# A change to a kernel

A Trainium2 kernel in raw Bass. Each change is traced through the code before it is run; then its result is given, and at the end why.

## The inputs

The reference program's inputs, by name, type and shape:

~~~text
L0_attn_x: float32 [4, 1024, 256]
L0_attn_Wq_down: float32 [256, 1024]
L0_attn_Wk_down: float32 [256, 1024]
L0_attn_Wv_down: float32 [256, 1024]
L0_attn_Wq_up_c: float32 [64, 8]
L0_attn_Wq_up_e: float32 [64, 8]
L0_attn_Wk_up_c: float32 [64, 8]
L0_attn_Wk_up_e: float32 [64, 8]
L0_attn_Wv_up: float32 [64, 16]
L0_attn_Wc: float32 [256, 256]
L0_ffn_router_w: float32 [8, 256]
L0_ffn_router_b: float32 [8]
L0_ffn_temperature: float32 [1]
L0_ffn_wg: float32 [8, 256, 512]
L0_ffn_wp: float32 [8, 256, 512]
L0_ffn_wo: float32 [8, 512, 256]
~~~

## The kernel

This version passes the check below. Parts that the changes do not touch are left out, as marked.

~~~python
import numpy as np
import concourse.bass as bass
from concourse import mybir
from contextlib import ExitStack
from collections import defaultdict
B, T, C, H, L, DH = 4, 1024, 256, 16, 64, 16
N = B * T
E, FF = 8, 512
NU = 16
GB = ((0, 1, 2), (3,))
GI = tuple(len(g) * T // 128 for g in GB)
HT = tuple(2 * n + E - 1 for n in GI)
HM = max(HT)
TILES = [(hf, i) for hf in range(2) for i in range(HT[hf])]
# ... lines 15 to 27 stand in the diff
    def add(self, *item):
        self.order.append(item)
    def job(self, *key):
        while self.held[self.turn % 3]:
            self.turn += 1
        k = self.turn % 3
        self.turn += 1
# ... lines 35 to 40 stand in the diff
        self.mark("act_x" if who == "A" else "dve_x", "f", *key)
class Lane:
    def __init__(self, most=1000):
        self.items, self.most = [], most
    def add(self, key, gen, weight, begin, end):
        self.items.append([key, gen, weight, begin, end, 0.0])
# ... lines 47 to 57 left out
    def finish(self, key):
        while any(it[0] == key for it in self.items):
            try:
                next(self.items[0][1])
            except StopIteration:
# ... lines 63 to 69 stand in the diff
                add("fold", i, a)
                job("fold", i, a)
                emptied("A", "fold", i, a)
# ... lines 73 to 84 left out
    def project(u):
        for ph in range(4):
# ... lines 87 to 121 stand in the diff
        yield 0.6
    def rstd(key):
        mark("rs", "rs", *key)
        add("rs0", *key)
# ... lines 126 to 143 stand in the diff
        add("el", b)
# ... lines 145 to 157 left out
        for part in "jklmnopq":
# ... lines 159 to 170 left out
    def clear_rows():
        for hf in range(2):
# ... lines 173 to 200 stand in the diff
            add("ot", u, q)
            job("ot", u, q)
            emptied("D", "ot", u, q)
# ... lines 204 to 210 left out
    U = 4608
    lanes = [Lane(1), Lane(), Lane(1), Lane(1), Lane()]
    lanes[4].add(("z", 0), clear_rows(), sum(HT), U * 1, U * 11)
    lanes[3].add(("r", 0), after(route(0)), 57, U * 13.07, U * 14.785)
    for u in range(NU):
# ... lines 216 to 222 stand in the diff
            lanes[2].add(("e", u // 4 - 1), batch_end(u // 4 - 1), 14, U * u + 1503, U * u + (2.0 if u < 12 else 0.674) * U)
    base = 0
    def spread(cols):
        for lane in lanes:
            lane.upto(base + cols)
# ... lines 228 to 233 left out
    for u in range(NU):
# ... lines 235 to 241 left out
        if u == 13:
            lanes[4].finish(("z", 0))
            lanes[2].finish(("e", 2))
        lanes[0].finish(("p", u + 2))
# ... lines 246 to 252 stand in the diff
        i0 = 8 * GB[hf][0]
# ... lines 254 to 274 left out
    early, late = rest(), combine(0, (24,))
# ... lines 276 to 325 left out
    def wait_ge(self, sem, value):
        if self.past.get(sem.name, 0) < value:
            self.past[sem.name] = value
            self.e.wait_ge(sem, value)
def program(nc, x, xT, wdT, wup_q, wup_k, wup_v, wc, cst, rope, rwT, rb, temp, wg, wp, wo, xs0, xs1, ys0, ys1, out):
    f32, f32r, bf, i32 = mybir.dt.float32, mybir.dt.float32r, mybir.dt.bfloat16, mybir.dt.int32
    ALU = mybir.AluOpType
    ACT = mybir.ActivationFunctionType
    AX = mybir.AxisListType.X
    NEG = -3.0e38
    xs, ys = (xs0, xs1), (ys0, ys1)
    pl_ = plan()
    order, at = pl_.order, pl_.at
    ctx = ExitStack()
    with ctx:
        def sb(name, shape, dt=f32, c=ctx):
            return c.enter_context(nc.sbuf_tensor(name, shape, dt))
# ... lines 343 to 364 stand in the diff
        lg = sb("lg", [128, 32, E])
# ... lines 366 to 376 left out
        dgm = sb("dgm", [24, 24])
# ... lines 378 to 382 left out
        WC = sb("WC", [128, 2, C + E])
# ... lines 384 to 394 stand in the diff
        ctx.enter_context(att)
# ... lines 396 to 403 left out
        XT1 = xt_("XT1")
# ... lines 405 to 418 stand in the diff
        att.close()
        W = sb("W", [128, E * WSZ])
        WH, WL = sb("WH", [128, 3, 2 * FF]), sb("WL", [128, 3, 2 * FF])
        xg, xh, xl = sb("xg", [128, 3, C]), sb("xh", [128, 2, 2, 128]), sb("xl", [128, 2, 2, 128])
# ... lines 423 to 425 left out
        def bank(*key):
            return X[:, pl_.bank[key], :]
        def claim(q, *key):
            was = pl_.before[key]
# ... lines 430 to 435 stand in the diff
            return q, kb, off, 512 - off
        def bcast_e(v, n):
            return v.unsqueeze(2).to_broadcast([128, n, E])
        def route_views(hf):
            nb, ni, i0 = len(GB[hf]), GI[hf], 8 * GB[hf][0]
            l = lg[:, i0:i0 + ni, :]
            l4 = l.rearrange("p (b i) e -> p b i e", b=nb)
            R = [r[:, 0:ni, :] for r in rt]
            Q = [r[:, 0:ni] for r in rs]
            Z = [r[:, 0:E] for r in re_]
# ... lines 446 to 452 left out
        @block.sync
# ... lines 454 to 460 stand in the diff
                    e.dma_start(UP[64 * a:64 * a + 64, i, 16 * a:16 * a + 16], w).then_inc(d_w[i], 16)
                e.dma_start(WD[i][:, :, :], wdT[i].rearrange("(j p) c -> p j c", p=128)).then_inc(d_w[i], 16)
            e.dma_start(XT[0][:, :, :], xTv[:, :, 0:T]).then_inc(d_xt[0], 16)
            e.dma_start(RP[:, :, :], rope).then_inc(d_c, 16)
            e.dma_start(WC[:, :, 0:C], wc.rearrange("(k p) n -> p k n", p=128)).then_inc(d_c, 16)
            e.dma_start(RW[:, :, :], rwT.rearrange("(k p) n -> p k n", p=128)).then_inc(d_c, 16)
            e.dma_start(RBT[:, 0:E], rb.partition_broadcast(128)).then_inc(d_c, 16)
# ... lines 468 to 488 stand in the diff
                    for sl in range(3):
                        for which, src in ((0, qo[sl]), (1, ko[sl])):
                            for h in range(2):
                                e.dma_start(KQ[s][64 * h + 16 * sl:64 * h + 16 * sl + 16, which, :, :],
                                            src[64 * which + 32 * h:64 * which + 32 * h + 32, :]).then_inc(d_kq[s], 16)
                elif kind == "mt":
# ... lines 495 to 510 stand in the diff
                    q.wait_ge(pool_init, 1)
# ... lines 512 to 521 stand in the diff
                    for i in range(loaded, 20 if u == 14 else 24):
                        src, w = ((wg, FF), (wp, FF), (wo, C))[i % 3]
                        e.dma_start(W[:, i * 1024:i * 1024 + 1024].rearrange("p (k f) -> p k f", f=w),
                                    src[i // 3].rearrange("(k p) f -> p k f", p=128)).then_inc(d_fw, 16)
                    loaded = 20
                elif kind == "moe":
                    q.wait_ge(pe_pv, 192)
                    q.wait_ge(pe_x, at["x", "ot", 15, 1])
                elif kind == "fe":
                    j, = a
                    hf, i = TILES[j]
                    q.wait_ge(d_sc[hf], 32 * GI[hf])
# ... lines 534 to 541 left out
                elif kind == "co":
# ... lines 543 to 545 left out
                    else:
                        q.wait_ge(dve_co, at["co", n])
                    e.dma_start(out[n * 128:(n + 1) * 128, :], x1[:, n, :]).then_inc(d_o, 16)
            q.wait_ge(d_o, 16 * 32)
# ... lines 550 to 556 stand in the diff
                    b = claim(q, "fold", i, h)
# ... lines 558 to 588 left out
                elif kind == "pj":
                    u, ch, phase = a
# ... lines 591 to 621 stand in the diff
                    q.wait_ge(dve_mm, u + 1)
# ... lines 623 to 652 stand in the diff
                    u, h = a
                    b = claim(q, "ot", u, h)
                    q.wait_ge(act_o, 2 * u + h + 1)
                    for i in range(4):
                        t = e.transpose(b[:, i * 128:i * 128 + 128], ot[:, i * 128:i * 128 + 128], ident)
# ... lines 658 to 675 stand in the diff
                    nb, ni, i0, l, l4, R, Q, Z, Z2 = route_views(hf)
                    if step == "d":
                        b = claim(q, "r", hf, r, "d")
                        q.wait_ge(dve_z2, 3 * hf + r + 1)
                        e.transpose(b[0:nb * E, 0:128], Z2[0], ident).then_inc(pe_x, 1)
# ... lines 681 to 687 stand in the diff
                        e.matmul(b[:, 0:ni * E], ones, R[0].rearrange("p i e -> p (i e)"), start=True, stop=True).then_inc(pe_x, 1)
# ... lines 689 to 739 left out
        def _(e):
            q = Queue(e)
            e.preload_act_table_set("natural_log_exp_and_others")
            for kind, *a in order:
# ... lines 744 to 747 left out
                elif kind == "rw":
                    q.wait_ge(pe_x, at["x", "rw1"])
                    e.copy(WCT[:, :, :], bank("rw1").rearrange("p (a c) -> p a c", a=2)).then_inc(act_x, 1)
                elif kind == "pj":
# ... lines 752 to 785 stand in the diff
                    if u or h:
                        q.wait_ge(pe_x, at["x", "ot", u if h else u - 1, 1 - h])
# ... lines 788 to 799 stand in the diff
                    ve, r, tmp, nm = (lnr[i][:, 0:n] for i in range(4))
                    q.wait_ge(dve_ve, k)
                    e.activation(tmp, ve, ACT.Ln).then_inc(act_ln, 1)
                    q.wait_ge(act_ln, 2 * k - 1)
                    e.activation(r, tmp, ACT.Exp, scale=-0.5).then_inc(act_ln, 1)
                elif kind == "r":
                    hf, r, step = a
                    nb, ni, i0, l, l4, R, Q, Z, Z2 = route_views(hf)
# ... lines 808 to 856 left out
                elif kind == "co":
                    n, i = a
                    if i % 2:
                        q.wait_ge(dve_nm, 5 + (n >= 24))
                        e.activation(x1[:, n, :], x1[:, n, :], ACT.Identity, bias=lnr[3][:, i:i + 1],
                                     scale=lnr[1][:, i:i + 1]).then_inc(act_co, 1)
        @block.vector
        def _(e):
            q = Queue(e)
            chained = 0
            def link(t):
                nonlocal chained
                chained += 1
                t.then_inc(dve_c, 1)
# ... lines 871 to 881 left out
            e.memset(UP[:, :, :], 0.0).then_inc(dve_init, 1)
            e.memset(O[:, :], 0.0)
# ... lines 884 to 892 stand in the diff
                    b = bank("we", i)
                    q.wait_ge(pe_x, at["x", "we", i])
                    for ct in range(2):
                        src = b[:, ct * 256:ct * 256 + 256]
# ... lines 897 to 903 left out
                elif kind == "rw":
# ... lines 905 to 910 left out
                    e.tensor_copy(WC[:, :, C:C + E], bank("rw2")[:, 0:2 * E].rearrange("p (c e) -> p c e", c=2)).then_inc(dve_x, 1)
                    link(e.tensor_scalar(RBT[:, E:E + 1], RBT[:, E:E + 1], 0.1, None, ALU.max))
# ... lines 913 to 958 stand in the diff
                    b, g = u // 4, u % 4
                    q.wait_ge(pe_x, at["x", "ot", u, h])
                    if u or h:
                        q.wait_ge(dve_x, at["f", "ot", u if h else u - 1, 1 - h])
# ... lines 963 to 969 stand in the diff
                    b, n = a
                    z, d, p = x1[:, b * 8 + n, :], lg[:, b * 8 + n, :], n % 2
# ... lines 972 to 978 stand in the diff
                    linked()
                    link(e.bn_stats(st6[:, p, :], z))
                    linked()
                    link(e.bn_aggr(mv[:, n, :], st6[:, p, :]))
                elif kind == "rs0":
                    n = a[-1]
                    k = at["rs", *a]
                    ve = lnr[0][:, 0:n]
# ... lines 987 to 996 left out
                elif kind == "rs1":
                    n = a[-1]
                    k = at["rs", *a]
                    ve, r, tmp, nm = (lnr[i][:, 0:n] for i in range(4))
# ... lines 1001 to 1016 left out
                elif kind == "r":
                    hf, r, step = a
                    nb, ni, i0, l, l4, R, Q, Z, Z2 = route_views(hf)
# ... lines 1020 to 1171 left out
        def _(e):
# ... lines 1173 to 1176 left out
            e.iota(REV[:, :], pattern=[[-1, E]], base=E, channel_multiplier=0, allow_small_or_imprecise_dtypes=True).then_inc(pool_init, 1)
            for kind, *a in order:
                if kind == "pj":
# ... lines 1180 to 1192 stand in the diff
                    elif phase == 3:
                        q.wait_ge(act_part, at["h", u, ch])
                        e.tensor_tensor(pl[:, cs].bitcast(f32r), t1[:, ch, :], ph[:, cs], ALU.subtract).then_inc(pool_rope, 1)
                elif kind == "s":
# ... lines 1197 to 1204 stand in the diff
                    q.wait_ge(dve_nm, b + 1)
# ... lines 1206 to 1229 left out
                elif kind == "cw":
                    hf, = a
# ... lines 1232 to 1238 stand in the diff
                        q.wait_ge(dve_yg, n - 3)
# ... lines 1240 to 1244 left out
def kernel(**inputs):
    import concourse.bacc as bacc
    from concourse.bass_utils import run_bass_kernel_spmd
# ... lines 1248 to 1256 stand in the diff
    rope = np.zeros((16, 2, T), np.float32)
    rope[:8, 0] = 1.0
# ... lines 1259 to 1271 stand in the diff
    }
# ... lines 1273 to 1281 left out
~~~

## The check

Each version is built for the chip and then run in the instruction-level simulator with its race detector on. The run must end, and the outputs must be finite and agree with the reference within bounds. A version can fail by a data race, a semaphore race, a deadlock, NaN or inf, wrong values, a read of memory that it has not written, or a refusal by the build. The simulator fills memory that was never written with NaN and refuses most reads of bytes that still belong to an earlier tile. The race detector takes semaphore waits and drains, with what follows from them, as order. Queue order serves between TensorE's matmuls and transposes, except in the row-tile case below; on another engine it does not order a compute instruction's write after an earlier compute instruction's read, whatever the distance. It also counts as data races, when nothing orders them, two engines on one PSUM bank and 32-partition quadrant, reads included; two matmuls from different row tiles of one tiling mode into one bank and quadrant; and two Pool instructions in which different Q7 cores both read or both write the same 16 partitions, the cores being counted from each operand's start partition. A wait on an engine's compute instruction covers its earlier compute instructions. Most reads of SBUF or PSUM bytes last written under another tensor's name are refused, padding included.

## Change 1, to the kernel above

~~~diff
--- before.py
+++ after.py
@@ -15,13 +15,18 @@
 NT = len(TILES)
 WSZ = 2 * FF * 2 + 4 * C
 STEPS = [(q, kb) for q in range(2) for kb in range(4 * q + 4)]
-MAXES = [(p, qb, k0, min((qb + 1) * 128, k0 + 512)) for p in range(2) for qb in range(8)
-         for k0 in range(0, (qb + 1) * 128, 512)]
+ROWS = (0, 2, 4, 6, 1, 5, 3, 7)
+BANKS = (([(7, 0, 512, 0)], 28, 1), ([(7, 512, 1024, 0)], 29, 1), ([(6, 0, 512, 0)], 15, 1),
+         ([(4, 512, 640, 0), (6, 512, 896, 128)], 11, 4), ([(5, 0, 512, 0)], 23, 1),
+         ([(1, 0, 256, 0), (5, 512, 768, 256)], 18, 4), ([(4, 0, 512, 0)], 8, 1), ([(3, 0, 512, 0)], 24, 1),
+         ([(0, 0, 128, 0), (2, 0, 384, 128)], 3, 4))
+MAXES = [(p, *bank) for p in range(2) for bank in BANKS]
 EDGE = [n for n, (q, kb) in enumerate(STEPS) if kb >= 4 * q]
 class Plan:
     def __init__(self):
         self.order, self.at, self.count = [], {}, defaultdict(int)
         self.bank, self.before, self.left, self.held, self.turn = {}, {}, [None] * 3, [False] * 3, 0
+        self.score = {}
     def mark(self, sem, *key):
         self.count[sem] += 1
         self.at[key] = self.count[sem]
@@ -35,6 +40,8 @@
         self.held[k] = True
         self.bank[key], self.before[key] = k, self.left[k]
         self.mark("pe_x", "x", *key)
+    def sjob(self, *key):
+        self.score[key] = len(self.score)
     def emptied(self, who, *key):
         k = self.bank[key]
         self.held[k], self.left[k] = False, (who, *key)
@@ -63,7 +70,7 @@
                 self.items.pop(0)
 def plan():
     p = Plan()
-    add, mark, job, emptied = p.add, p.mark, p.job, p.emptied
+    add, mark, job, emptied, sjob = p.add, p.mark, p.job, p.emptied, p.sjob
     def fold():
         for i in range(3):
             for a in range(2):
@@ -87,35 +94,31 @@
             for ch in range(2):
                 add("pj", u, ch, ph)
                 if ph == 0:
-                    job("pj", u, ch)
-                    emptied("A", "pj", u, ch)
+                    sjob("pj", u, ch)
                     mark("pool_rope", "A", u, ch)
-                elif ph == 1:
-                    mark("dve_swap", "swap", u, ch)
                 elif ph == 2:
                     mark("pool_rope", "B", u, ch)
                     mark("pool_rope", "C", u, ch)
-                else:
+                elif ph == 3:
                     mark("act_part", "h", u, ch)
                     mark("pool_rope", "D", u, ch)
                 yield 1
         add("pd", u)
     def values(b):
-        for i in range(8):
+        for i in range(4):
             add("v", b, i)
-            job("v", b, i)
-            emptied("A", "v", b, i)
-            yield 0.5
+            sjob("v", b, i)
+            yield 1
     def maxima(u):
-        for n, (p, qb, k0, k1) in enumerate(MAXES):
+        for n in range(len(MAXES)):
             add("m", u, n)
             for a in range(2):
                 job("m", u, n, a)
             for a in range(2):
                 emptied("D", "m", u, n, a)
-            yield (k1 - k0) / 480 + 0.14
+            yield 1
         add("mm", u)
-        yield 1.159
+        yield 0.5
         add("mt", u)
         job("mt", u)
         emptied("D", "mt", u)
@@ -126,18 +129,22 @@
         yield 0.6
         add("rs1", *key)
     def batch_end(b):
-        for i in range(9):
-            if i < 8:
+        for i in range(5):
+            if i < 4:
                 add("et", b, i)
-                job("et", b, i)
-                emptied("A", "et", b, i)
-                yield 0.4
+                if b < B - 1:
+                    sjob("et", b, i)
+                else:
+                    job("et", b, i)
+                    emptied("A", "et", b, i)
+                yield 0.8
             if i == 0:
                 continue
-            add("ep", b, i - 1)
-            job("ep", b, i - 1)
-            emptied("D", "ep", b, i - 1)
-            yield 1.0
+            for n in (2 * i - 2, 2 * i - 1):
+                add("ep", b, n)
+                job("ep", b, n)
+                emptied("D", "ep", b, n)
+                yield 1.0
         yield from rstd(("e", b, 8))
         add("en", b)
         yield 1.5
@@ -173,28 +180,28 @@
             for h in range(HT[hf]):
                 add("z", hf, h)
                 yield 1
-    pending = []
+    pending, late = [], []
+    def values_product():
+        u, n = late.pop(0)
+        add("pv", u, n)
+        q, kb = STEPS[n]
+        if kb == 4 * q + 3:
+            add("oc", u, q)
+            pending.append((u, q))
     def attend(u, spread):
-        cols, late = 0, None
-        def pv(n):
-            add("pv", u, n)
-            q, kb = STEPS[n]
-            if kb == 4 * q + 3:
-                add("oc", u, q)
-                pending.append((u, q))
+        cols = 0
         for n, (q, kb) in enumerate(STEPS):
             w = 512 - max(0, kb * 128 - q * 512)
             for pr in range(2):
                 add("s", u, n, pr)
+                sjob("s", u, n, pr)
                 spread(cols + (0.35, 0.484)[pr] * w)
             turn_out()
-            if late is not None:
-                pv(late)
+            if len(late) == 2:
+                values_product()
             cols += w
-            late = n
+            late.append((u, n))
             spread(cols)
-        pv(late)
-        spread(4608)
     def turn_out():
         while pending:
             u, q = pending.pop(0)
@@ -216,7 +223,7 @@
         if u + 2 < NU:
             lanes[0].add(("p", u + 2), project(u + 2), 8, U * u - 1785 * (u > 0), U * u + 3214)
         if u + 1 < NU:
-            lanes[1].add(("m", u + 1), maxima(u + 1), 27, U * u - 300 * (u > 0), U * (u + 1) - 300)
+            lanes[1].add(("m", u + 1), maxima(u + 1), 19.1, U * u - 900 * (u > 0), U * (u + 1) - 900)
         if u % 4 == 2 and u // 4 + 1 < B:
             lanes[2].add(("v", u // 4 + 1), values(u // 4 + 1), 4, U * u, U * u + 4000)
         if u % 4 == 0 and u:
@@ -246,7 +253,9 @@
         lanes[1].finish(("m", u + 1))
         if u % 4 == 3:
             lanes[2].finish(("v", b + 1))
-    turn_out()
+    while late:
+        values_product()
+        turn_out()
     lanes[3].finish(("r", 0))
     add("moe")
     def combine(hf, groups):
@@ -343,22 +352,22 @@
         def sem(name):
             return ctx.enter_context(nc.semaphore(name))
         pe_x, pe_s, pe_pv, pe_up = (sem(n) for n in ("pe_x", "pe_s", "pe_pv", "pe_up"))
-        act_x, act_p, act_o, act_part, act_fn, act_ln, act_w, act_relu, act_ca, act_co, act_xh = (
-            sem("act_" + n) for n in ("x", "p", "o", "part", "fn", "ln", "w", "relu", "ca", "co", "xh"))
-        dve_x, dve_swap, dve_mm, dve_mb, dve_init, dve_we, dve_c, dve_ve, dve_nm, dve_lg, dve_fn, dve_z2, dve_mask, dve_pos, dve_wgt, dve_eid, dve_co, dve_yg, dve_wl, dve_h = (
-            sem("dve_" + n) for n in ("x", "swap", "mm", "mb", "init", "we", "c", "ve", "nm", "lg", "fn", "z2", "mask", "pos",
+        act_x, act_s, act_o, act_part, act_fn, act_ln, act_w, act_relu, act_ca, act_co, act_xh = (
+            sem("act_" + n) for n in ("x", "s", "o", "part", "fn", "ln", "w", "relu", "ca", "co", "xh"))
+        dve_x, dve_mm, dve_init, dve_we, dve_c, dve_ve, dve_nm, dve_lg, dve_fn, dve_z2, dve_mask, dve_pos, dve_wgt, dve_eid, dve_co, dve_yg, dve_wl, dve_h = (
+            sem("dve_" + n) for n in ("x", "mm", "init", "we", "c", "ve", "nm", "lg", "fn", "z2", "mask", "pos",
                                       "wgt", "eid", "co", "yg", "wl", "h"))
         pool_rope, pool_init, pool_nrm, pool_wl, pool_tri = (sem("pool_" + n) for n in ("rope", "init", "nrm", "wl", "tri"))
         d_cst, d_c, d_x, d_z, d_fw, d_o = (sem("d_" + n) for n in ("cst", "c", "x", "z", "fw", "o"))
         d_w, d_kq, d_m, d_g, d_one = ([sem(f"d_{n}{i}") for i in range(3)] for n in ("w", "kq", "m", "g", "one"))
-        d_xt, d_sc = ([sem(f"d_{n}{i}") for i in range(2)] for n in ("xt", "sc"))
+        d_xt, d_sc, d_sw = ([sem(f"d_{n}{i}") for i in range(2)] for n in ("xt", "sc", "sw"))
         d_y = [[sem(f"d_y{hf}{i}") for i in range(2)] for hf in range(2)]
         d_cb = [sem(f"d_cb{i}") for i in range(4)]
         S = [ctx.enter_context(nc.psum_tensor(f"S{i}", [128, 2, 512], f32)) for i in range(2)]
         O = ctx.enter_context(nc.psum_tensor("O", [128, 512], f32))
         X = ctx.enter_context(nc.psum_tensor("X", [128, 3, 512], f32))
-        CST = sb("CST", [128, 5, 128])
-        ident, maskd, upper, ones = (CST[:, i, :] for i in range(4))
+        CST = sb("CST", [128, 3, 128])
+        ident, upper, ones = (CST[:, i, :] for i in range(3))
         x1 = sb("x1", [128, 32, 256])
         wgt = sb("wgt", [128, 2, 32])
         posi = sb("posi", [128, 2, 32], i32)
@@ -384,11 +393,10 @@
         UP = sb("UP", [128, 3, 32])
         ot = sb("ot", [128, 512])
         rec = sb("rec", [128, 4, 4])
-        yT = sb("yT", [128, 2, 2, 128])
-        mx = sb("mx", [128, 2, 32, 2])
-        MQ = sb("MQ", [128, 512], bf)
+        yT = sb("yT", [128, 2, 2, 2, 128])
+        mx = sb("mx", [128, 2, 4, 32])
+        BM = sb("BM", [128, 4, 128], bf)
         mm_ = sb("mm", [128, 32])
-        mT = sb("mT", [32, 2, 128])
         mb = sb("mb", [32, 2, 2, 128])
         zt = sb("zt", [128, C])
         att = ExitStack()
@@ -405,14 +413,14 @@
         RP = sb("RP", [128, 2, T], c=att)
         WE = sb("WE", [128, 2, 3 * C + E], c=att)
         tr, tq, t1 = (sb(n, [128, 2, 512], c=att) for n in ("tr", "tq", "t1"))
-        ph, pl = (sb(n, [128, T], c=att) for n in ("ph", "pl"))
+        ph, pl = (n[:, :, :].rearrange("p a t -> p (a t)") for n in (tr, t1))
         with ExitStack() as before:
-            WD2 = sb("WD2", [128, 8, C], c=before)
+            WD2, BMF = sb("WD2", [128, 8, C], c=before), sb("BMF", [128, 4, 128], c=before)
         KQ2 = kq_("KQ2")
         KQ0 = kq_("KQ0")
         with ExitStack() as before:
             FT, WCT = sb("FT", [128, 3, 2, C], c=before), sb("WCT", [128, 2, C], c=before)
-        P = sb("P", [128, 2, 2, 2, 512], c=att)
+        P = sb("P", [128, 2, 3, 2, 512], c=att)
         V1 = sb("V1", [128, 8, H, 17], c=att)
         XT, V, KQ, WD = [XT0, XT1], [V0, V1], [KQ0, KQ1, KQ2], [WD0, WD1, WD2]
         yn = [yn0, yn1[:, :].rearrange("p (i c) -> p i c", i=8)]
@@ -430,6 +438,15 @@
             if was:
                 q.wait_ge(act_x if was[0] == "A" else dve_x, at["f", *was[1:]])
             return bank(*key)
+        def half(*key):
+            return S[pl_.score[key] % 2]
+        def claim_half(q, *key):
+            k = pl_.score[key]
+            if k >= 2:
+                q.wait_ge(act_s, k - 1)
+            return half(*key)
+        def scored(*key):
+            return pl_.score[key] + 1
         def width(n):
             q, kb = STEPS[n]
             off = max(0, kb * 128 - q * 512)
@@ -454,7 +471,8 @@
         def _(e):
             q = Queue(e)
             xTv = xT.rearrange("(k p) t -> p k t", p=128)
-            e.dma_start(CST[:, :, :], cst).then_inc(d_cst, 16)
+            e.dma_start(CST[:, :, :], cst[:, 0:3, :]).then_inc(d_cst, 16)
+            e.dma_start(BMF[:, :, :], cst[:, 3:7, :]).then_inc(d_cst, 16)
             q.wait_ge(dve_init, 1)
             for i, w in enumerate((wup_q, wup_k, wup_v)):
                 for a in range(2):
@@ -468,21 +486,32 @@
             e.dma_start(RBT[:, E:E + 1], temp.partition_broadcast(128)).then_inc(d_c, 16)
             e.dma_start(XT[1][:, :, :], xTv[:, :, T:2 * T]).then_inc(d_xt[1], 16)
             e.dma_start(x1[:, :, :], x.rearrange("(i p) c -> p i c", p=128)).then_inc(d_x, 16)
-            q.wait_ge(d_cst, 16)
+            q.wait_ge(d_cst, 32)
             for i in range(3):
                 if i:
                     q.wait_ge(pe_x, at["x", "fold", 2, 1])
+                    q.wait_ge(dve_init, 2)
                 for a in range(2):
                     for n in range(2):
                         e.dma_start(KQ[i][64 * a + 48 + n:64 * a + 49 + n, 1, :, :].rearrange("o p (q t) -> o (p q) t", q=8),
-                                    CST[0:16, 3, :]).then_inc(d_one[i], 16)
+                                    CST[0:16, 2, :]).then_inc(d_one[i], 16)
             loaded = 0
             for kind, *a in order:
-                if kind == "pd":
+                if kind == "pj" and a[2] == 1:
+                    u, ch, phase = a
+                    q.wait_ge(act_s, scored("pj", u, ch))
+                    if u:
+                        q.wait_ge(d_kq[(u - 1) % 3], 192 * ((u - 1) // 3 + 1))
+                    else:
+                        q.wait_ge(dve_init, 2)
+                    for row in range(16, 128, 32):
+                        e.dma_start(tr[row:row + 8, ch, :], tq[row + 8:row + 16, ch, :]).then_inc(d_sw[ch], 16)
+                        e.dma_start(tr[row + 8:row + 16, ch, :], tq[row:row + 8, ch, :]).then_inc(d_sw[ch], 16)
+                elif kind == "pd":
                     u, = a
                     s = u % 3
                     if u >= 3:
-                        q.wait_ge(pe_s, 24 * (u - 2))
+                        q.wait_ge(pe_s, scored("s", u - 3, 11, 1))
                     q.wait_ge(pe_x, at["x", "fold", 2, 1])
                     q.wait_ge(pool_rope, at["D", u, 1])
                     qo, ko = (ph, ph, pl), (ph, pl, ph)
@@ -495,16 +524,16 @@
                     u, = a
                     s = u % 3
                     if u >= 3:
-                        q.wait_ge(pe_s, 24 * (u - 2))
-                    q.wait_ge(dve_mb, u + 1)
+                        q.wait_ge(pe_s, scored("s", u - 3, 11, 1))
+                    q.wait_ge(dve_x, at["f", "mt", u])
                     for n in range(2):
                         for h in range(2):
                             e.dma_start(KQ[s][64 * h + 48 + n:64 * h + 49 + n, 0, :, :].rearrange("o p (q t) -> o (p q) t", q=8),
                                         mb[16 * h:16 * h + 16, u % 2, n, :]).then_inc(d_m[s], 16)
                 elif kind == "xt":
                     b, = a
-                    q.wait_ge(pe_x, at["x", "pj", 4 * (b - 2) + 3, 1])
-                    q.wait_ge(pe_x, at["x", "v", b - 2, 7])
+                    q.wait_ge(pe_s, scored("pj", 4 * (b - 2) + 3, 1))
+                    q.wait_ge(pe_s, scored("v", b - 2, 3))
                     e.dma_start(XT[b % 2][:, :, :], xTv[:, :, b * T:(b + 1) * T]).then_inc(d_xt[b % 2], 16)
                 elif kind == "z":
                     hf, h = a
@@ -512,10 +541,10 @@
                     e.dma_start(xs[hf][h * 128:h * 128 + 128, :], zt[:, :]).then_inc(d_z, 16)
                 elif kind == "fw":
                     u, = a
-                    q.wait_ge(pe_s, 24 * u)
-                    q.wait_ge(pe_x, at["x", "pj", 15, 1])
-                    q.wait_ge(pe_x, at["x", "v", 3, 7])
-                    q.wait_ge(pe_x, at["x", "et", 2, 7])
+                    q.wait_ge(pe_s, scored("s", u - 1, 11, 1))
+                    q.wait_ge(pe_s, scored("pj", 15, 1))
+                    q.wait_ge(pe_s, scored("v", 3, 3))
+                    q.wait_ge(pe_s, scored("et", 2, 3))
                     q.wait_ge(pe_pv, 12 * 12)
                     q.wait_ge(pool_rope, at["D", 15, 1])
                     q.wait_ge(d_kq[0], 192 * 6)
@@ -550,7 +579,7 @@
         @block.tensor
         def _(e):
             q = Queue(e)
-            q.wait_ge(d_cst, 16)
+            q.wait_ge(d_cst, 32)
             for kind, *a in order:
                 if kind == "fold":
                     i, h = a
@@ -591,31 +620,39 @@
                     if phase:
                         continue
                     n, g = u // 4, u % 4
-                    b = claim(q, "pj", u, ch)
+                    b = claim_half(q, "pj", u, ch)
                     q.wait_ge(d_xt[n % 2], 16 * (n // 2 + 1))
                     q.wait_ge(dve_x, at["f", "we", 1])
                     for kt in range(2):
-                        t = e.matmul(b, WE[:, kt, g * 128:g * 128 + 128], XT[n % 2][:, kt, ch * 512:ch * 512 + 512],
+                        t = e.matmul(b[:, 0, :], WE[:, kt, g * 128:g * 128 + 128], XT[n % 2][:, kt, ch * 512:ch * 512 + 512],
                                      start=kt == 0, stop=kt == 1)
-                    t.then_inc(pe_x, 1)
+                    t.then_inc(pe_s, 1)
                 elif kind == "v":
                     n, i = a
-                    b = claim(q, "v", n, i)
+                    b = claim_half(q, "v", n, i)
                     q.wait_ge(d_xt[n % 2], 16 * (n // 2 + 1))
                     q.wait_ge(dve_x, at["f", "rw0"])
-                    for kt in range(2):
-                        t = e.matmul(b[:, 0:264], XT[n % 2][:, kt, i * 128:i * 128 + 128], WE[:, kt, 512:776], start=kt == 0, stop=kt == 1)
-                    t.then_inc(pe_x, 1)
+                    for h in range(2):
+                        j = 256 * i + 128 * h
+                        for kt in range(2):
+                            t = e.matmul(b[:, h, 0:264], XT[n % 2][:, kt, j:j + 128], WE[:, kt, 512:776], start=kt == 0, stop=kt == 1)
+                    t.then_inc(pe_s, 1)
                 elif kind == "m":
                     u, n = a
-                    p, qb, k0, k1 = MAXES[n]
-                    two = [claim(q, "m", u, n, h) for h in range(2)]
+                    p, segments, slot, many = MAXES[n]
                     q.wait_ge(d_kq[u % 3], 192 * (u // 3 + 1))
-                    for h, b in enumerate(two):
-                        rows = slice(64 * h, 64 * h + 48)
-                        e.matmul(b[:, 0:k1 - k0], KQ[u % 3][rows, 0, p, qb * 128:qb * 128 + 128].bitcast(f32r),
-                                 KQ[u % 3][rows, 1, p, k0:k1].bitcast(f32r),
-                                 start=True, stop=True).then_inc(pe_x, 1)
+                    q.wait_ge(dve_init, 2)
+                    for h in range(2):
+                        b = claim(q, "m", u, n, h)
+                        rows, both = slice(64 * h, 64 * h + 48), slice(64 * h, 64 * h + 64)
+                        for qb, k0, k1, c in segments:
+                            c1, edge = c + k1 - k0, k1 == (qb + 1) * 128
+                            t = e.matmul(b[:, c:c1], KQ[u % 3][rows, 0, p, qb * 128:qb * 128 + 128].bitcast(f32r),
+                                         KQ[u % 3][rows, 1, p, k0:k1].bitcast(f32r), start=True, stop=not edge, skip_group_check=True)
+                            if edge:
+                                e.matmul(b[:, c1 - 128:c1], BM[both, 0, :], BM[both, 2, :], start=False, stop=False, skip_group_check=True)
+                                t = e.matmul(b[:, c1 - 64:c1], BM[both, 1, :], BM[both, 3, 64:128], start=False, stop=True, skip_group_check=True)
+                        t.then_inc(pe_x, 1)
                 elif kind == "mt":
                     u, = a
                     b = claim(q, "mt", u)
@@ -623,30 +660,29 @@
                     e.transpose(b[0:32, 0:128], mm_[:, :], ident).then_inc(pe_x, 1)
                 elif kind == "s":
                     u, n, pr = a
-                    s, g = u % 3, 12 * u + n
+                    s = u % 3
                     qh, kb, off, w = width(n)
-                    if g:
-                        q.wait_ge(act_p, 2 * g + pr - 1)
+                    b = claim_half(q, "s", u, n, pr)
                     q.wait_ge(d_kq[s], 192 * (u // 3 + 1))
                     q.wait_ge(d_m[s], 64 * (u // 3 + 1))
                     q.wait_ge(d_one[s], 64)
                     for h in range(2):
                         rows = slice(64 * h, 64 * h + 50)
-                        t = e.matmul(S[pr][:, h, 0:w], KQ[s][rows, 1, pr, kb * 128:kb * 128 + 128].bitcast(f32r),
+                        t = e.matmul(b[:, h, 0:w], KQ[s][rows, 1, pr, kb * 128:kb * 128 + 128].bitcast(f32r),
                                      KQ[s][rows, 0, pr, qh * 512 + off:qh * 512 + 512].bitcast(f32r), start=True, stop=True)
                     t.then_inc(pe_s, 1)
                 elif kind == "pv":
                     u, n = a
                     b, g, k = u // 4, u % 4, 12 * u + n
                     qh, kb, off, w = width(n)
-                    q.wait_ge(act_p, 2 * k + 2)
+                    q.wait_ge(act_s, scored("s", u, n, 1))
                     if n in EDGE:
                         q.wait_ge(pool_tri, 2 * (8 * u + EDGE.index(n) + 1))
-                    q.wait_ge(act_x, at["f", "v", b, 7])
+                    q.wait_ge(act_s, scored("v", b, 3))
                     if kb == 0:
                         q.wait_ge(act_o, 2 * u + qh)
                     for j in range(4):
-                        t = e.matmul(O[32 * j:32 * j + 17, off:512], V[b % 2][:, kb, g * 4 + j, :], P[:, j // 2, k % 2, j % 2, 0:w],
+                        t = e.matmul(O[32 * j:32 * j + 17, off:512], V[b % 2][:, kb, g * 4 + j, :], P[:, j // 2, k % 3, j % 2, 0:w],
                                      start=kb == 0, stop=kb == 4 * qh + 3, skip_group_check=True)
                     t.then_inc(pe_pv, 1)
                 elif kind == "ot":
@@ -658,18 +694,23 @@
                     t.then_inc(pe_x, 1)
                 elif kind == "et":
                     n, i = a
-                    b = claim(q, "et", n, i)
                     q.wait_ge(dve_x, at["f", "ot", 4 * n + 3, 1])
-                    for kt in range(2):
-                        t = e.transpose(b[:, kt * 128:kt * 128 + 128], yn[n % 2][:, i, kt * 128:kt * 128 + 128], ident)
-                    t.then_inc(pe_x, 1)
+                    b = claim_half(q, "et", n, i)[:, 0, :] if n < B - 1 else claim(q, "et", n, i)
+                    for h in range(2):
+                        for kt in range(2):
+                            j = 256 * h + 128 * kt
+                            t = e.transpose(b[:, j:j + 128], yn[n % 2][:, 2 * i + h, kt * 128:kt * 128 + 128], ident)
+                    t.then_inc(pe_s if n < B - 1 else pe_x, 1)
                 elif kind == "ep":
                     n, i = a
                     b = claim(q, "ep", n, i)
-                    q.wait_ge(act_x, at["f", "et", n, i])
+                    if n < B - 1:
+                        q.wait_ge(act_s, scored("et", n, i // 2))
+                    else:
+                        q.wait_ge(act_x, at["f", "et", n, i // 2])
                     q.wait_ge(dve_x, at["f", "rw2"])
                     for kt in range(2):
-                        t = e.matmul(b[:, 0:264], yT[:, i % 2, kt, :], WC[:, kt, :], start=kt == 0, stop=kt == 1)
+                        t = e.matmul(b[:, 0:264], yT[:, i // 2 % 2, i % 2, kt, :], WC[:, kt, :], start=kt == 0, stop=kt == 1)
                     t.then_inc(pe_x, 1)
                 elif kind == "r":
                     hf, r, step = a
@@ -681,7 +722,7 @@
                     elif step == "f":
                         b = claim(q, "r", hf, r, "f")
                         q.wait_ge(dve_mask, 4 * hf + r + 1)
-                        e.matmul(b[:, 0:nb * E], CST[0:nb * E, 3, :], dgm[0:nb * E, 0:nb * E], start=True, stop=True).then_inc(pe_x, 1)
+                        e.matmul(b[:, 0:nb * E], CST[0:nb * E, 2, :], dgm[0:nb * E, 0:nb * E], start=True, stop=True).then_inc(pe_x, 1)
                     elif step == "h":
                         b = claim(q, "r", hf, r, "h")
                         q.wait_ge(act_fn, at["fn", hf, r, "g"])
@@ -752,34 +793,33 @@
                     u, ch, phase = a
                     cs = slice(ch * 512, ch * 512 + 512)
                     if phase == 0:
-                        q.wait_ge(pe_x, at["x", "pj", u, ch])
+                        q.wait_ge(pe_s, scored("pj", u, ch))
                         if u:
                             q.wait_ge(pool_rope, at["B", u - 1, ch])
-                        e.copy(tq[:, ch, :], bank("pj", u, ch)).then_inc(act_x, 1)
+                        e.copy(tq[:, ch, :], half("pj", u, ch)[:, 0, :]).then_inc(act_s, 1)
                     elif phase == 3:
                         q.wait_ge(pool_rope, at["C", u, ch])
-                        if u:
-                            q.wait_ge(d_kq[(u - 1) % 3], 192 * ((u - 1) // 3 + 1))
                         e.copy(ph[:, cs].bitcast(f32r), t1[:, ch, :]).then_inc(act_part, 1)
                 elif kind == "v":
                     b, i = a
-                    X_ = bank("v", b, i)
-                    q.wait_ge(pe_x, at["x", "v", b, i])
+                    b2 = half("v", b, i)
+                    q.wait_ge(pe_s, scored("v", b, i))
                     q.wait_ge(dve_init, 2)
                     if b >= 2:
                         q.wait_ge(pe_pv, 48 * (b - 1))
-                    e.copy(V[b % 2][:, i, :, 0:16], X_[:, 0:256].rearrange("p (h d) -> p h d", h=H))
-                    e.copy(lg[:, b * 8 + i, :], X_[:, 256:264]).then_inc(act_x, 1)
+                    e.copy(V[b % 2][:, 2 * i:2 * i + 2, :, 0:16], b2[:, :, 0:256].rearrange("p i (h d) -> p i h d", h=H))
+                    j = b * 8 + 2 * i
+                    e.copy(lg[:, j:j + 2, :], b2[:, :, 256:264]).then_inc(act_s, 1)
                 elif kind == "s":
                     u, n, pr = a
                     g = 12 * u + n
                     w = width(n)[3]
-                    q.wait_ge(pe_s, 2 * g + pr + 1)
-                    if g >= 2:
-                        q.wait_ge(pe_pv, g - 1)
+                    q.wait_ge(pe_s, scored("s", u, n, pr))
+                    if g >= 3:
+                        q.wait_ge(pe_pv, g - 2)
                     elif g == 0:
                         q.wait_ge(pe_x, at["x", "rw2"])
-                    e.activation(P[:, pr, g % 2, :, 0:w], S[pr][:, :, 0:w], ACT.Exp, scale=0.25).then_inc(act_p, 1)
+                    e.activation(P[:, pr, g % 3, :, 0:w], half("s", u, n, pr)[:, :, 0:w], ACT.Exp, scale=0.25).then_inc(act_s, 1)
                 elif kind == "oc":
                     u, h = a
                     q.wait_ge(pe_pv, 12 * u + (4 if h == 0 else 12))
@@ -788,12 +828,16 @@
                     e.copy(ot[:, :], O[:, :]).then_inc(act_o, 1)
                 elif kind == "et":
                     b, i = a
-                    q.wait_ge(pe_x, at["x", "et", b, i])
                     if i >= 2:
-                        q.wait_ge(pe_x, at["x", "ep", b, i - 2])
+                        q.wait_ge(pe_x, at["x", "ep", b, 2 * i - 3])
                     elif b:
-                        q.wait_ge(pe_x, at["x", "ep", b - 1, i + 6])
-                    e.copy(yT[:, i % 2, :, :], bank("et", b, i)[:, 0:256].rearrange("p (k t) -> p k t", k=2)).then_inc(act_x, 1)
+                        q.wait_ge(pe_x, at["x", "ep", b - 1, 2 * i + 5])
+                    if b < B - 1:
+                        q.wait_ge(pe_s, scored("et", b, i))
+                        e.copy(yT[:, i % 2, :, :, :], half("et", b, i)[:, 0, :].rearrange("p (i k t) -> p i k t", i=2, k=2)).then_inc(act_s, 1)
+                    else:
+                        q.wait_ge(pe_x, at["x", "et", b, i])
+                        e.copy(yT[:, i % 2, :, :, :], bank("et", b, i).rearrange("p (i k t) -> p i k t", i=2, k=2)).then_inc(act_x, 1)
                 elif kind == "rs0":
                     n = a[-1]
                     k = at["rs", *a]
@@ -884,9 +928,9 @@
             e.memset(mx[:, :, :, :], NEG)
             for v in V:
                 e.memset(v[:, :, :, 16], 1.0)
-            e.memset(MQ[:, 0:384], 0.0)
-            q.wait_ge(d_cst, 16)
-            e.tensor_copy(MQ[:, 384:512], maskd).then_inc(dve_init, 1)
+            e.memset(tr[:, :, :], 0.0)
+            q.wait_ge(d_cst, 32)
+            e.tensor_copy(BM[:, :, :], BMF[:, :, :]).then_inc(dve_init, 1)
             for kind, *a in order:
                 if kind == "we":
                     i, = a
@@ -913,46 +957,37 @@
                     linked()
                     link(e.reciprocal(RBT[:, E + 1:E + 2], RBT[:, E:E + 1]))
                     ts(RBT[:, 0:E], RBT[:, 0:E], RBT[:, E + 1:E + 2], ALU.mult)
-                elif kind == "pj":
-                    u, ch, phase = a
-                    if phase == 1:
-                        q.wait_ge(act_x, at["f", "pj", u, ch])
-                        if u:
-                            q.wait_ge(pool_rope, at["C", u - 1, ch])
-                        e.stream_shuffle(tr[:, ch, :], tq[:, ch, :], [i ^ 2 for i in range(32)]).then_inc(dve_swap, 1)
                 elif kind == "m":
                     u, n = a
-                    p, qb, k0, k1 = MAXES[n]
-                    w = k1 - k0
+                    p, segments, slot, many = MAXES[n]
                     if u >= 2:
                         q.wait_ge(dve_mm, u - 1)
                     for h in range(2):
-                        b, i = bank("m", u, n, h), 16 * h + 8 * p + qb
                         q.wait_ge(pe_x, at["x", "m", u, n, h])
-                        if k1 < (qb + 1) * 128:
-                            t = e.tensor_reduce(mx[:, u % 2, i, 0:1], b[:, 0:w], AX, ALU.max)
-                        else:
-                            t = e.tensor_tensor_reduce(b[:, 0:w], b[:, 0:w], MQ[:, 512 - w:512], 1.0, NEG, ALU.add, ALU.max,
-                                                       mx[:, u % 2, i, 1:2])
-                        t.then_inc(dve_x, 1)
+                        e.tensor_reduce(mx[:, u % 2, 2 * h + p, slot:slot + many], bank("m", u, n, h).rearrange("p (n k) -> p n k", n=many),
+                                        AX, ALU.max).then_inc(dve_x, 1)
                 elif kind == "mm":
                     u, = a
                     q.wait_ge(dve_x, at["f", "m", u, len(MAXES) - 1, 1])
                     if u:
                         q.wait_ge(pe_x, at["x", "mt", u - 1])
-                    e.tensor_reduce(mm_[:, :], mx[:, u % 2, :, :], AX, ALU.max).then_inc(dve_mm, 1)
+                    into = mm_[:, :].rearrange("q (h j i o) -> q o h i j", h=4, j=2, i=2)
+                    e.tensor_reduce(mm_[:, :].rearrange("q (h r o) -> q o h r", h=4, r=4)[:, 0],
+                                    mx[:, u % 2, :, 0:16].rearrange("q h (r n) -> q h r n", n=4), AX, ALU.max)
+                    e.tensor_reduce(into[:, 1], mx[:, u % 2, :, 16:32].rearrange("q h (i j n) -> q h i j n", i=2, j=2), AX,
+                                    ALU.max).then_inc(dve_mm, 1)
                 elif kind == "mt":
                     u, = a
                     s = u % 2
                     q.wait_ge(pe_x, at["x", "mt", u])
                     if u >= 2:
-                        q.wait_ge(dve_mb, u - 1)
+                        q.wait_ge(dve_x, at["f", "mt", u - 2])
                         q.wait_ge(d_m[(u - 2) % 3], 64 * ((u - 2) // 3 + 1))
-                    e.tensor_scalar(mT[:, s, :], bank("mt", u)[0:32, 0:128], -1.0, None, ALU.mult).then_inc(dve_x, 1)
-                    q.wait_ge(dve_x, at["f", "mt", u])
-                    link(e.tensor_copy(mb[:, s, 0, :].bitcast(f32r), mT[:, s, :]))
+                    m = bank("mt", u)[0:32, 0:128]
+                    link(e.tensor_scalar(mb[:, s, 0, :].bitcast(f32r), m, -1.0, None, ALU.mult))
                     linked()
-                    e.tensor_tensor(mb[:, s, 1, :].bitcast(f32r), mT[:, s, :], mb[:, s, 0, :], ALU.subtract).then_inc(dve_mb, 1)
+                    e.scalar_tensor_tensor(out=mb[:, s, 1, :].bitcast(f32r), in0=m, scalar=-1.0, in1=mb[:, s, 0, :], op0=ALU.mult,
+                                           op1=ALU.subtract).then_inc(dve_x, 1)
                 elif kind == "ot":
                     u, h = a
                     v = bank("ot", u, h).rearrange("p (a h d) -> p a h d", a=4, h=4)
@@ -963,7 +998,7 @@
                     link(e.reciprocal(rec[:, :, :], v[:, :, :, 16]))
                     linked()
                     if b >= 2:
-                        q.wait_ge(pe_x, at["x", "et", b - 2, 7])
+                        q.wait_ge(pe_s, scored("et", b - 2, 3))
                     e.tensor_tensor(yn[b % 2][:, h * 4:h * 4 + 4, g * 64:g * 64 + 64].rearrange("p a (h d) -> p a h d", h=4),
                                     v[:, :, :, 0:16], rec[:, :, :].unsqueeze(3).to_broadcast([128, 4, 4, 16]), ALU.mult).then_inc(dve_x, 1)
                 elif kind == "ep":
@@ -972,7 +1007,7 @@
                     bk = bank("ep", b, n)
                     q.wait_ge(pe_x, at["x", "ep", b, n])
                     q.wait_ge(d_x, 16)
-                    q.wait_ge(act_x, at["f", "v", b, 7])
+                    q.wait_ge(act_s, scored("v", b, 3))
                     linked()
                     link(e.tensor_tensor(z, bk[:, 0:256], z, ALU.add))
                     e.tensor_tensor(d, bk[:, 256:264], d, ALU.add).then_inc(dve_x, 1)
@@ -1180,13 +1215,13 @@
                     u, ch, phase = a
                     cs = slice(ch * 512, ch * 512 + 512)
                     if phase == 0:
-                        q.wait_ge(act_x, at["f", "pj", u, ch])
+                        q.wait_ge(act_s, scored("pj", u, ch))
                         q.wait_ge(d_c, 80)
                         if u:
-                            q.wait_ge(pool_rope, at["D", u - 1, ch])
+                            q.wait_ge(d_kq[(u - 1) % 3], 192 * ((u - 1) // 3 + 1))
                         e.tensor_tensor(t1[:, ch, :], tq[:, ch, :], RP[:, 0, cs], ALU.mult).then_inc(pool_rope, 1)
                     elif phase == 2:
-                        q.wait_ge(dve_swap, at["swap", u, ch])
+                        q.wait_ge(d_sw[ch], 128 * (u + 1))
                         e.tensor_tensor(tr[:, ch, :], tr[:, ch, :], RP[:, 1, cs], ALU.mult).then_inc(pool_rope, 1)
                         q.wait_ge(pool_rope, at["B", u, ch])
                         e.tensor_tensor(t1[:, ch, :], t1[:, ch, :], tr[:, ch, :], ALU.add).then_inc(pool_rope, 1)
@@ -1197,8 +1232,8 @@
                     u, n, pr = a
                     if n in EDGE:
                         g = 12 * u + n
-                        q.wait_ge(act_p, 2 * g + pr + 1)
-                        e.affine_select(P[:, pr, g % 2, :, 0:128], P[:, pr, g % 2, :, 0:128], pattern=[[0, 2], [1, 128]],
+                        q.wait_ge(act_s, scored("s", u, n, pr))
+                        e.affine_select(P[:, pr, g % 3, :, 0:128], P[:, pr, g % 3, :, 0:128], pattern=[[0, 2], [1, 128]],
                                         compare_op=ALU.is_ge, fill=zero, base=0, channel_multiplier=-1).then_inc(pool_tri, 1)
                 elif kind == "en":
                     b, = a
@@ -1232,7 +1267,7 @@
                     for s_ in range(2):
                         q.wait_ge(d_y[hf][s_], 16 * sum(t[0] == hf and k % 2 == s_ for k, t in enumerate(TILES)))
                     q.wait_ge(dve_pos, 2 * hf + 2)
-                    q.wait_ge(pe_x, at["x", "et", 3, 7])
+                    q.wait_ge(pe_x, at["x", "et", 3, 3])
                 elif kind == "cg":
                     n, = a
                     if n >= 4:
@@ -1248,9 +1283,10 @@
     a = {k: np.asarray(v) for k, v in inputs.items()}
     c = np.ascontiguousarray
     p = np.arange(128)
-    cst = np.stack([np.eye(128), np.where(p[None, :] <= p[:, None], 0.0, -3.0e38),
-                    np.where(p[:, None] < p[None, :], 1.0, 0.0), np.ones((128, 128)),
-                    np.where(p[None, :] >= p[:, None], 0.0, -3.0e38)], 1).astype(np.float32)
+    r64 = p[:, None] % 64
+    sel = [np.where(p[None, :] == r64 + 64 * i, 1.0, 0.0) for i in range(2)]
+    later = [np.where(p[None, :] > r64 + 64 * i, -3.0e38, 0.0) for i in range(2)]
+    cst = np.stack([np.eye(128), np.where(p[:, None] < p[None, :], 1.0, 0.0), np.ones((128, 128)), *sel, *later], 1).astype(np.float32)
     inv = (1.0 / np.float32(10000.0) ** (np.arange(0, 8, 2, dtype=np.float32) / np.float32(8))).astype(np.float32)
     fr = np.arange(T, dtype=np.float32)[:, None] * inv[None, :]
     cos, sin = (f(np.concatenate([fr, fr], 1)).astype(np.float32).T for f in (np.cos, np.sin))
@@ -1259,13 +1295,14 @@
     rope[8:, 0] = cos
     rope[8::2, 1] = -sin[0::2]
     rope[9::2, 1] = sin[1::2]
-    rope = c(np.tile(np.repeat(rope, 2, 0), (4, 1, 1)))
+    perm = [*range(8), *range(8, 16, 2), *range(9, 16, 2)]
+    rope = c(np.tile(np.repeat(rope[perm], 2, 0), (4, 1, 1)))
     x = a["L0_attn_x"].reshape(N, C)
     wdT = np.stack([a[f"L0_attn_W{n}_down"].T for n in "qkv"])
     arrays = {
         "x": c(x), "xT": c(x.T), "wdT": c(wdT),
-        "wup_q": c(np.concatenate([a["L0_attn_Wq_up_c"], a["L0_attn_Wq_up_e"]], 1)),
-        "wup_k": c(np.concatenate([a["L0_attn_Wk_up_c"], a["L0_attn_Wk_up_e"]], 1)),
+        "wup_q": c(np.concatenate([a["L0_attn_Wq_up_c"], a["L0_attn_Wq_up_e"]], 1)[:, perm]),
+        "wup_k": c(np.concatenate([a["L0_attn_Wk_up_c"], a["L0_attn_Wk_up_e"]], 1)[:, perm]),
         "wup_v": c(a["L0_attn_Wv_up"]), "wc": c(a["L0_attn_Wc"]), "cst": cst, "rope": rope,
         "rwT": c(a["L0_ffn_router_w"].T), "rb": c(a["L0_ffn_router_b"]), "temp": c(a["L0_ffn_temperature"]),
         "wg": c(a["L0_ffn_wg"]), "wp": c(a["L0_ffn_wp"]), "wo": c(a["L0_ffn_wo"]),
~~~

### Trace

1. Hunks in order.
   - Constants: `MAXES` becomes nine banks per `p`, with slot and count. `Plan.score` and `sjob` are new.
   - Plan: `pj`, `v`, and `et` of batches 0 to 2 move from `X` to the `S` halves. `v` and `et` go in pairs. `pv` runs two steps late.
   - Semaphores: `act_s` and `d_sw` come in; `act_p`, `dve_swap` and `dve_mb` go.
   - SBUF: `CST` shrinks, `yT`, `mx` and `P` grow, `BM` replaces `MQ`, `mT` goes, `ph`/`pl` become views of `tr`/`t1`, and `BMF` is added beside `WD2`.
   - Sync: `cst` loads in two DMAs, row swaps by DMA, new waits in `pd`, `mt`, `xt` and `fw`.
   - PE: halves are claimed, and the causal mask is added by two BM matmuls. ACT, DVE and Pool follow. On the host, `perm` and seven constant planes.

2. Do the `S` halves rotate safely? `claim_half` for score k waits `act_s >= k-1`, the evacuation of k-2. For k=0 and 1 there is no wait; for k=2 the value is 1. Each of `s`, `pj`, `v` and early `et` raises `pe_s` once and `act_s` once, in plan order. `v` has two copies and only the second increments, which covers the first. Counts and users agree.

3. Does the triple `P` survive the extra delay? At g=3, ACT waits `pe_pv >= 1`, the product of step 0, which PE issues in step 2. At g=191 it waits 189. PE issues that product before the scores of 191, so no cycle forms. Pool's triangle writes are waited on by `pv` through `pool_tri`. At a unit boundary, step 1 issues the old `(u-1,11)` and its `oc`, step 2 issues `ot`, then `pv(u,0)` with `act_o >= 2u`. `et` begins at offset 1503, after that `ot` at about 1020. It closes.

4. Are the row maxima mapped correctly? Slots 0:16 in fours are rows 0,2,4,6. The bank at slot 3 gives row 0 slot 3 and row 2 slots 4 to 6; slot 11 serves row 4 and 12 to 14 row 6; 15 and 8 finish them. Slots 16:32 are rows 1,5,3,7: 18,19 row 1; 20,21,23 row 5; 24 row 3; 28,29 row 7. `into[:, 1]` sends (i,j) to 4j+2i+1, giving 1,5,3,7. All four-way banks have their 512 columns written. The mapping holds.

5. Does a second `start=True` in a bank destroy a partial sum? The first segment's mask matmuls are issued before the second segment starts. The Trainium skill's page on PSUM says `first_mm` clears bits, not data, so finished columns remain. `sel0` with `later0` masks k>q for q<64; `sel1` with `later1[64:128]` masks the upper half. -3.0e38 is finite in bf16. Both use row tile 64h, and each `h` has its own bank.

6. Are the swaps ordered? Rows 16..23 and 24..31 of every 32 hold dims 8,10,12,14 and 9,11,13,15 doubled, as `perm` puts them. Eight DMAs add 128, and Pool waits `128*(u+1)`. Before overwriting `tr`, sync waits `d_kq` of u-1, so `ph` has been read; Pool does the same for `t1`. Rows 0..15 of `tr` are zero at first, later old `ph`, multiplied by zero. `tq` is rewritten only after `B`, which waited the swaps.

7. `yT`: `et` i=2 waits `ep` 1, i=3 waits `ep` 3; in the next batch i=0 and 1 wait `ep` 5 and 7. Those are exactly the readers of each half. `mb` is guarded by `f mt` and `d_m`. `mm_` waits the previous transpose.

8. `BMF` is 2 KiB after the 8 KiB `WD2`, inside the 16 KiB of `KQ2`. The first write there (i=2 of the ones) waits both the last fold and `dve_init >= 2`. Reads of `BM` wait that too. Space changes by -8192+8192+512+2048-1024-1024 = +512 bytes; the total cannot be formed.

9. Does anything depend on where the `att` tensors lie? Yes: after `att.close()`, `W` begins at the base of `att`, and `fw` fills it during attention. At u=14 it writes chunks up to 20, 4096 bytes each, so bytes 0..81920; at u=15 up to 24, so 98304. Those counts did not change, while `ph` and `pl` (8192 bytes) vanished from before `KQ2`.

10. Which tensors precede `KQ2`? Some declarations are left out. The `fw` waits and the visible names indicate `XT0` 8192, `V0` 8704, `yn0` 8192, `KQ1` 16384 (over `WD0`/`WD1`, consistent with its wait on the last fold), `XT1` 8192, `RP` 8192, `WE` 6208 and `tr`,`tq`,`t1` 12288. Their sum is 76352. With the old `ph`,`pl` it was 84544, so 81920 stopped short of `KQ2`, and 98304 stopped short of `KQ0` at 100928. Both old limits fit this layout closely.

11. In the new layout `KQ2` spans 76352..92736 and `KQ0` starts at 92736. The u=14 `fw` waits only `scored("s", 13, 11, 1)` and older work. Its chunks 18 and 19 then write 73728..81920, over the first 5568 bytes of `KQ2`. Unit 14 uses `KQ[14 % 3]`, which is `KQ2`: its `s` matmuls read the query half there. Nothing printed orders those reads against the DMA. At u=15 the bytes 92736..98304 hit `KQ0`, read by unit 15.

12. Could an unseen tensor of 5.5 KiB or more restore the gap? Only the omitted lines could say; the fit of 20 and 24 to the old sum speaks against it. The other new accesses close: the riskiest of them, the `tr`/`ph` alias, closes with the `d_kq` wait. The forecast is that weight DMAs into `W` race with the score matmuls reading `KQ2`, reported as a data race, with a refused read under the other name as the runner-up.

Verdict before the run: it fails with a data race (chance of passing: 36 in 100).

### Result

The version failed with a data race.

~~~text
RaceCondition: Single-core race (core 0)
WRITE(W) without proper synchronization with prior op READ(KQ2) which is PE instruction #3441, but this WRITE is only synchronized with PE instructions through #3436. The current op is SDMA packets on HWDGE queue of SP (qSPDynamicHW) engines 0,1,2,3,4,5,6,7,8,9,10,11,12,13,14,15 (#637 on engine 0).
Prior Instruction I-5841 :  PE Matmult wait:S[d_m2]>=320 out=[dt.float32@S0_set:[[1024, 128], [1, 512]]] in=[dt.float32r@KQ2_set:[[4096, 50], [1, 512]], dt.float32r@KQ2_set+2048:[[4096, 50], [1, 128]]] start_tensor_calc=True stop_tensor_calc=True tile_size=(64, 128) tile_position=(0, 0) 
Current Instruction I-788 :  SP DMACopy out=[dt.float32@W_set+18432:[[24576, 128], [512, 2], [1, 512]]] in=[dt.float32@wg_set+786432:[[512, 128], [65536, 2], [1, 512]]] queue=qSPDynamicHW mode=Copy oob_is_err=True cce_op=AluOpType.bypass single_packet=False ant_dge_precooked=True  update:S[d_fw]+=16
~~~

## Trying a fix

Step 11: `W_set+18432` is chunk 18, bytes 73728 to 77824, meeting `KQ2` at 76352; `d_m2>=320` marks unit 14. Limits must become 18 and 22, the last two chunks waiting for unit 15 in `moe`. Padding would spend SBUF whose total is unprinted.

~~~diff
--- before.py
+++ after.py
@@ -549,12 +549,16 @@
                     q.wait_ge(pool_rope, at["D", 15, 1])
                     q.wait_ge(d_kq[0], 192 * 6)
-                    for i in range(loaded, 20 if u == 14 else 24):
+                    for i in range(loaded, 18 if u == 14 else 22):
                         src, w = ((wg, FF), (wp, FF), (wo, C))[i % 3]
                         e.dma_start(W[:, i * 1024:i * 1024 + 1024].rearrange("p (k f) -> p k f", f=w),
                                     src[i // 3].rearrange("(k p) f -> p k f", p=128)).then_inc(d_fw, 16)
-                    loaded = 20
+                    loaded = 18
                 elif kind == "moe":
                     q.wait_ge(pe_pv, 192)
                     q.wait_ge(pe_x, at["x", "ot", 15, 1])
+                    for i in range(22, 24):
+                        src, w = ((wg, FF), (wp, FF), (wo, C))[i % 3]
+                        e.dma_start(W[:, i * 1024:i * 1024 + 1024].rearrange("p (k f) -> p k f", f=w),
+                                    src[i // 3].rearrange("(k p) f -> p k f", p=128)).then_inc(d_fw, 16)
                 elif kind == "fe":
                     j, = a
~~~

At u=14 the writes end at 73728, below `KQ2`; at u=15 they end at 90112, below `KQ0` at 92736. Chunks 22 and 23 follow `pe_pv >= 192`, which covers unit 15's reads. The order and the total of 24 increments on `d_fw` stay. The likely remaining risks are a left-out reader of `W` that relies on an earlier load, and a second fault later in the kernel that the first one hid. Chance of passing: 77 in 100.

The patched version passed the check.

The run confirms that the race is gone and that the check finds nothing behind it; the patched version was not run on a chip. The patch cures the fault. It gives up loading chunks 18 and 19 during unit 14, and 22 and 23 during unit 15. "Limits must become 18 and 22" is too strong: smaller limits serve too, if the chunks they leave out are still loaded later and in order, and 76352 rests on left-out declarations. Padding before `KQ2` would be another way if SBUF has the room; it was not run. No run tested the 22 limit alone.

## Why change 1 failed

The rule comes from the message: a write needs an order after an earlier read of the same bytes. Before the change, the 8192 bytes of `ph` and `pl` ahead of `KQ2` kept the prefill below the buffers still in use.

A chip could be harmed too (not run): by the code nothing keeps the weights from landing in queries that unit 14 still reads. The Trainium skill's DMA page says DMA engines do not wait on semaphores. Any wait happens at the issuing sequencer, and here it covers unit 13.

The trace in hindsight. The forecast was right. Step 11 decided it, and its first overlap holds: `fw` at u=14 reaches `KQ2`, ordered only behind unit 13's scores.

Step 10 rested on left-out declarations. Its sum does come to 76352, and the message confirms that chunk 18 reaches `KQ2`. That settles step 12's doubt about an unseen tensor large enough to restore the gap. The exact base is still unprinted. The second overlap, chunks 22 and 23 on `KQ0` in unit 15, was not reported by the failing run. The patched version avoids it as well, but no run tested it alone.

To carry over. When a change shrinks or aliases tensors in a region that a later tensor reuses early, recompute where the surviving tensors now start and compare that with each hard-coded prefill limit and the readers its waits cover.
